# A change to a kernel

A Trainium2 kernel in raw Bass. Each change is traced through the code before it is run; then its result is given, and at the end why.

## The inputs

From the reference program:

~~~python
kernel_name = 'mk_adj_resnorm_d4_adj_r2_76e7c8'
~~~

The reference program's inputs, by name, type and shape:

~~~text
x: float32 [2048, 128]
adj: float32 [2048, 2048]
L0_gnn_W1: float32 [64, 128]
L0_gnn_W2: float32 [64, 64]
L0_gnn_W3: float32 [64, 128]
L0_gnn_U1: float32 [2, 128, 128]
L0_gnn_U2: float32 [2, 128, 128]
L0_gnn_ln_g: float32 [128]
L0_gnn_ln_b: float32 [128]
L1_gnn_gat_W: float32 [3, 128, 128]
L1_gnn_gat_a: float32 [3, 256, 1]
L1_gnn_edge_Wih: float32 [384, 128]
L1_gnn_edge_Whh: float32 [384, 128]
L1_gnn_edge_bih: float32 [384]
L1_gnn_edge_bhh: float32 [384]
L1_gnn_node_Wih: float32 [384, 128]
L1_gnn_node_Whh: float32 [384, 128]
L1_gnn_node_bih: float32 [384]
L1_gnn_node_bhh: float32 [384]
L2_gnn_W: float32 [128, 128]
L2_gnn_b: float32 [128]
L3_gnn_W: float32 [128, 128]
L3_gnn_B: float32 [128]
~~~

## The kernel

This version passes the check below. Parts that the changes do not touch are left out, as marked.

~~~python
import concourse.bass as bass
from concourse import mybir
from contextlib import ExitStack, contextmanager
F32 = mybir.dt.float32
BF16 = mybir.dt.bfloat16
I32 = mybir.dt.int32
ALU = mybir.AluOpType
ACT = mybir.ActivationFunctionType
AX = mybir.AxisListType
P = 128
N = 2048
D = 128
T = N // P
HEADS = 3
DA = 64
STEPS = 2
HALF = T // 2
TOP_P = 0.9
BIG = 9.0e15
EPS = 1e-5
ALPHA = 0.2
TINY = 1e-18
ONE_BITS = 127 * 2 ** 23
RANGE_BITS = 2 ** 27
LAST_STEP = 512
ACT_TILES = 6
DVE_TILES = T - ACT_TILES
GROUP = ACT_TILES // 2
SEARCH = 18
assert RANGE_BITS == LAST_STEP * 2 ** SEARCH and N * 2.0 ** -16 < 1 - TOP_P
class Steps:
    def __init__(self, eng, sem):
        self.eng, self.sem, self.base, self.n = eng, sem, 0, 0
    def mark(self, ins):
        ins.then_inc(self.sem, 1)
        self.n += 1
    def wait(self):
        self.eng.wait_ge(self.sem, self.base + self.n)
    def link(self, ins):
        self.mark(ins)
        self.wait()
    @contextmanager
    def loop(self, start, end, per):
        base, n = self.base, self.n
        with self.eng.Fori(start, end) as i:
            self.base, self.n = (i - start if start else i) * per + (base + n), 0
            yield i
            assert self.n == per, (self.n, per)
        self.base, self.n = base, n + (end - start) * per
def build(nc, x, adj, adj_t, adj_diag, w1t, w2t, w3t, u1t, u2t, ln_g, ln_b, gat_w, gat_wt, gat_a,
          gru_w, gru_b, l2_w, l2_b, l3_w, l3_b, out):
    ctx = ExitStack()
    with ctx:
        def sb(name, shape, dt=F32):
            return ctx.enter_context(nc.sbuf_tensor(name, shape, dt))
        def sem(name):
            return ctx.enter_context(nc.semaphore(name))
        arena = sb("arena", [P, 49184])
        def at(word, *shape):
            n = 1
            for s in shape:
                n *= s
            v = arena[:, word:word + n]
            if len(shape) == 2:
                v = v.rearrange("p (a b) -> p a b", b=shape[1])
            if len(shape) == 3:
                v = v.rearrange("p (a b c) -> p a b c", b=shape[1], c=shape[2])
            return v
        def at16(word, *shape):
            n = 1
            for s in shape:
                n *= s
            v = arena[:, word:word + n // 2].bitcast(BF16)
            if len(shape) == 2:
                v = v.rearrange("p (a b) -> p a b", b=shape[1])
            return v
        probs = at(0, T, N)
# ... lines 78 to 80 left out
        scratch16 = [at16(32768 + 1024 * b, N) for b in range(2)]
# ... lines 82 to 99 left out
        guess = [at(17408, N), at(19456, N)]
        quot = [at(21504, N), at(23552, N)]
        ns_t = at(25600, N)
        pm_t = [at(27648, N), at(29696, N)]
# ... lines 104 to 128 left out
        ga, gw = sb("ga", [P, 2 * HEADS]), sb("gw", [P, HEADS * D])
        gwt = at(46080, HEADS, D)
        w_l2, w_l3 = sb("w_l2", [P, D]), sb("w_l3", [P, D])
        b_l2, b_l3 = sb("b_l2", [P, D]), sb("b_l3", [P, D])
        def stat(name, n=T, dt=F32):
            return sb(name, [P, n], dt)
        diag = stat("diag")
        neg_max, mass_all, target = stat("neg_max"), stat("mass_all"), stat("target")
        half_mass, half_max = stat("half_mass", 2 * T), [stat(f"half_max{b}", 2) for b in range(2)]
        low, trial, high = stat("low", dt=I32), stat("trial", dt=I32), stat("high", dt=I32)
        mass, under, mass_high = stat("mass"), stat("under", dt=I32), stat("mass_high")
        minus_step, minus_half = stat("minus_step", 1), stat("minus_half", 1)
        neg_trial, excess, signs = [stat(c, ACT_TILES) for c in ("neg_trial", "excess", "signs")]
        room = stat("room")
        row_sum, row_inv = stat("row_sum"), stat("row_inv")
        q_block = [sb(f"q_block{b}", [P, P]) for b in range(2)]
        s_sum, s_mean, s_var, s_sd, s_inv, s_new = [stat("ln_" + c) for c in ("sum", "mean", "var", "sd", "inv", "new")]
        u12 = stat("u12", 2 * HEADS)
        top = [[stat(f"top{b}{m}", 1) for m in range(2)] for b in range(3)]
        neg_top = [stat(f"neg_top{b}", 1) for b in range(3)]
        denom = [[stat(f"denom{b}{m}", 1) for m in range(2)] for b in range(3)]
        denom_all, denom_inv = stat("denom_all", 2 * HEADS), stat("denom_inv", 1)
        near_diag, diag_safe = stat("near_diag"), stat("diag_safe")
        d_inv, minus_one, tiny = stat("d_inv"), stat("minus_one", 1), stat("tiny", 1)
        near_dram = nc.dram_tensor("near_weights", (T, P, T, P), F32, kind="Internal").ap()
        wide = [ctx.enter_context(nc.psum_tensor(f"wide{b}", [P, N], F32)) for b in range(2)]
        def bank(b, n):
            return wide[b // 4][:, 512 * (b % 4):512 * (b % 4) + n]
        w_in, x_in_sem, gat_in, gru_in, out_done = sem("w_in"), sem("x_in_sem"), sem("gat_in"), sem("gru_in"), sem("out_done")
        consts = sem("consts")
        v_steps, p_steps = sem("v_steps"), sem("p_steps")
        node_rows = sem("node_rows")
        turned_ps, turned_sb = sem("turned_ps"), sem("turned_sb")
# ... lines 162 to 165 left out
        dropped, kept_ready, half_ps, half_sb = sem("dropped"), sem("kept_ready"), sem("half_ps"), sem("half_sb")
        a_ps, a_slots = sem("a_ps"), sem("a_slots")
        u_ps, z_done = sem("u_ps"), sem("z_done")
        searched, trials, act_mass = sem("searched"), [sem("trials0"), sem("trials1")], [sem("act_mass0"), sem("act_mass1")]
        a_steps = sem("a_steps")
        var_ready, sd_ready = sem("var_ready"), sem("sd_ready")
        layer_in = sem("layer_in")
        h_split = sem("h_split")
        c4_in = [sem(f"c4_in{b}") for b in range(4)]
        guess_ready, resid_ready, quot_slots, sens_ready, cut_done = [sem(c) for c in ("guess_ready", "resid_ready", "quot_slots", "sens_ready", "cut_done")]
        near_out = [sem("near_out0"), sem("near_out1")]
        diag_inv, diag_sens = sem("diag_inv"), sem("diag_sens")
        no_diag, size_ready, squared = sem("no_diag"), sem("size_ready"), sem("squared")
        masks, p1_ps, p1_slots = sem("masks"), sem("p1_ps"), sem("p1_slots")
        hT_ps, hT_sb = sem("hT_ps"), sem("hT_sb")
        u12_ps, u12_rep, e_ps, e_copied, e_done = sem("u12_ps"), sem("u12_rep"), sem("e_ps"), sem("e_copied"), sem("e_done")
        hw_ps, hw_sb = sem("hw_ps"), sem("hw_sb")
        row_in = sem("row_in")
        g_chunk_in = [sem("g_chunk_in0"), sem("g_chunk_in1")]
        row_ready, chunk_ready, edges, g_scores, g_exp, g_sum = sem("row_ready"), sem("chunk_ready"), sem("edges"), sem("g_scores"), sem("g_exp"), sem("g_sum")
        g_turned, g_mult, g_ps, g_used = sem("g_turned"), sem("g_mult"), sem("g_ps"), sem("g_used")
        sup_done, gT_ps, gT_sb = sem("sup_done"), sem("gT_ps"), sem("gT_sb")
        gru_ps, gru_rz, gru_cand, gru_tanh, gru_slots = sem("gru_ps"), sem("gru_rz"), sem("gru_cand"), sem("gru_tanh"), sem("gru_slots")
        y_ready, yT_ps, yT_sb = sem("y_ready"), sem("yT_ps"), sem("yT_sb")
        c2_in = [sem("c2_in0"), sem("c2_in1")]
# ... lines 191 to 196 left out
        W_LOADS = 16
        @block.sync
        def _(sp):
# ... lines 200 to 205 left out
            def stream(src, dst, loaded, used, uses, before=0):
                for b in range(2):
                    sp.dma_start(dst[b], src[b]).then_inc(loaded[b], 16)
                with sp.Fori(1, T // 2) as i:
                    for b in range(2):
                        for u, (per, base) in zip(used, uses):
                            sp.wait_ge(u, (i * 2 + (b - 1)) * per + base)
                        sp.dma_start(dst[b], src[bass.ds(i * 2 + b, 1)].rearrange("a p t c -> p (a t) c")
                                     ).then_inc(loaded[b], 16)
# ... lines 215 to 224 left out
            def near_and_next(i, b, more):
                sp.wait_ge(cut_done, i * 4 + (b + 1))
                sp.dma_start(near_dram[bass.ds(i * 4 + b, 1)].rearrange("a p t c -> p (a t c)"), quot[b % 2]).then_inc(near_out[b % 2], 16)
                if more:
                    sp.wait_ge(p1_ps, i * 4 + (b + 1))
                    sp.dma_start(chunk4[b], adj_t[bass.ds(i * 4 + (b + 4), 1)].rearrange("a p t c -> p (a t) c")).then_inc(c4_in[b], 16)
# ... lines 231 to 262 left out
        def _(pe):
            def turn(dst, src, done):
                for t in range(T):
                    mm = nc.tensor.transpose(dst[:, P * t:P * t + P], src[:, t, 0:D], ident[:, :])
                mm.then_inc(done, 1)
# ... lines 268 to 331 left out
            with pe.Fori(0, T // 4) as i:
                for b4 in range(4):
                    b = b4 % 2
                    pe.wait_ge(no_diag, i * 4 + (b4 + 1))
                    pe.wait_ge(p1_slots, i * 4 + (b4 + 1))
                    for j in range(T):
# ... lines 338 to 362 left out
            for t in range(T):
                if t >= 8:
                    pe.wait_ge(hw_sb, t - 7)
                nc.tensor.matmul(bank(t % 8, HEADS * D), h_t[:, P * t:P * t + P], gw[:, :], start=True, stop=True).then_inc(hw_ps, 1)
            pe.wait_ge(hw_sb, T)
            def turn_head(i, g):
                s = g % 3
                pe.wait_ge(g_sum, i * (2 * HEADS) + (g + 1))
                for j in range(T):
                    mm = nc.tensor.transpose(wide[0][:, P * j:P * j + P], scores[s][0][:, P * j:P * j + P], ident[:, :])
                mm.then_inc(g_turned, 1)
            def multiply_head(i, g):
                pe.wait_ge(g_mult, i * (2 * HEADS) + (g + 1))
                pe.wait_ge(g_used, i * (2 * HEADS) + (g + 1))
                k = g % HEADS
                for j in range(T):
                    mm = nc.tensor.matmul(bank(4 + g % 2, D), turned[g % 2][:, j, :], hw[:, j, D * k:D * k + D], start=(j == 0), stop=(j == T - 1))
                mm.then_inc(g_ps, 1)
            def turn_after(i, g):
                pe.wait_ge(g_mult, i * (2 * HEADS) + g)
                turn_head(i, g)
# ... lines 384 to 400 left out
            for c, gates_t in enumerate((ns_t, sup_t)):
                for t in range(T):
# ... lines 403 to 408 left out
                    nc.tensor.matmul(ps[:, 0:2 * D], h_t[:, ts], gru_ws[:, 2 * c + 1, 0:2 * D], start=False, stop=False)
                    nc.tensor.matmul(ps[:, 3 * D:4 * D], h_t[:, ts], gru_ws[:, 2 * c + 1, 2 * D:3 * D], start=False, stop=True).then_inc(gru_ps, 1)
            pe.wait_ge(y_ready, 1)
            turn(wide[1], y, yT_ps)
# ... lines 413 to 430 left out
            pe.wait_ge(msg_sb, 1)
            with pe.Fori(0, T // 2) as i:
                for b in range(2):
                    pe.wait_ge(c3_in[b], i * 16 + 16)
# ... lines 435 to 439 left out
        def _(act):
            copy = nc.scalar.copy
            def flat(a):
                return a.rearrange("p t c -> p (t c)")
            ast = Steps(act, a_steps)
            act.sem_inc(a_steps, 1)
            ast.n = 1
            act.sem_inc(exp_slots, 4)
            act.sem_inc(r_slots, 2)
# ... lines 449 to 451 left out
            for n in range(STEPS):
# ... lines 453 to 457 left out
                copy(k_t, wide[1][:, :]).then_inc(k_sb, 1)
                with act.Fori(0, T // 2) as i:
                    for b in range(2):
                        act.wait_ge(row_max, i * 2 + (T * n + b + 1))
                        t = i * 2 + b
                        for s in range(2):
                            half = slice(N // 2 * s, N // 2 * s + N // 2)
                            nc.scalar.activation(probs[:, bass.ds(t, 1), half], wide[b][:, half], ACT.Exp, bias=neg_max[:, bass.ds(t, 1)],
                                                 accum_out=half_mass[:, bass.ds(i * 4 + 2 * b + s, 1)]).then_inc(exp_slots, 1)
                def masses(it):
                    for g in range(2):
                        act.wait_ge(trials[g], it + ((SEARCH + 1) * n + 1))
                        for a in range(GROUP * g, GROUP * g + GROUP):
                            e = probs[:, DVE_TILES + a, :]
                            for m, (fn, acc) in enumerate(((ACT.Relu, excess), (ACT.Sign, signs))):
                                act.wait_ge(a_steps, ast.base + ast.n - 1)
                                ast.mark(nc.scalar.activation(act_scratch[m], e, fn, bias=neg_trial[:, a:a + 1],
                                                              accum_out=acc[:, a:a + 1]))
                        ast.wait()
                        act.sem_inc(act_mass[g], 1)
                def r_copy(t, b):
                    act.wait_ge(r_ps, t + (T * n + 1))
                    if n == 0:
                        copy(row_sum[:, bass.ds(t, 1)], bank(b, D + 1)[:, D:D + 1])
                    copy(r_new[:, bass.ds(t, 1), :], bank(b, D)).then_inc(r_slots, 1)
                with ast.loop(0, T // 2, 4 * ACT_TILES) as i:
                    for b in range(2):
                        masses(i * 2 + b)
                        r_copy(i * 2 + b, b)
                for it in range(T, SEARCH):
                    masses(it)
                act.wait_ge(searched, n + 1)
                with act.Fori(0, T // 2) as i:
                    for b in range(2):
                        for s in range(2):
                            act.wait_ge(half_ps, i * 4 + (2 * T * n + 2 * b + s + 1))
                            copy(kept_t[s], wide[0][:, 1024 * s:1024 * s + 1024]).then_inc(half_sb, 1)
                        act.wait_ge(a_ps, i * 2 + (T * n + b + 1))
                        copy(probs[:, bass.ds(i * 2 + b, 1), 0:D + 1], bank(4 + b, D + 1)).then_inc(a_slots, 1)
                act.wait_ge(turned_ps, 2 + 2 * n)
                copy(xf_t, wide[0][:, :]).then_inc(turned_sb, 1)
                act.wait_ge(turned_ps, 3 + 2 * n)
                copy(xa_t, wide[1][:, :]).then_inc(turned_sb, 1)
            def root(k):
                act.wait_ge(var_ready, k + 1)
                nc.scalar.activation(s_sd[:, :], s_var[:, :], ACT.Sqrt).then_inc(sd_ready, 1)
            root(0)
            root(1)
            act.sem_inc(p1_slots, 2)
            act.wait_ge(diag_inv, 1)
            ast.link(nc.scalar.activation(near_diag[:, :], near_diag[:, :], ACT.Square, bias=minus_one[:, :]))
            nc.scalar.activation(near_diag[:, :], near_diag[:, :], ACT.Exp, scale=-2.0).then_inc(diag_sens, 1)
            def inverse(i, b4):
                b = b4 % 2
                act.wait_ge(size_ready, i * 4 + (b4 + 1))
                act.wait_ge(quot_slots, i * 4 + (b4 + 1))
                ast.link(nc.scalar.activation(guess[b], size[b], ACT.Ln, bias=tiny[:, :]))
                nc.scalar.activation(guess[b], guess[b], ACT.Exp, scale=-1.0).then_inc(guess_ready, 1)
            def decay(i, b4):
                b = b4 % 2
                act.wait_ge(squared, i * 4 + (b4 + 1))
                nc.scalar.activation(quot[b], quot[b], ACT.Exp, scale=-2.0).then_inc(sens_ready, 1)
            def sums(i, b4):
                b = b4 % 2
                act.wait_ge(p1_ps, i * 4 + (b4 + 1))
                cs = bass.ds(i * (4 * P) + P * b4, P)
                copy(ns_t[:, cs], bank(b, P))
                copy(pm_t[0][:, cs], bank(b, 2 * P)[:, P:2 * P])
                copy(pm_t[1][:, cs], bank(b, 3 * P)[:, 2 * P:3 * P]).then_inc(p1_slots, 1)
            inverse(0, 0)
            for b4 in range(1, 4):
                inverse(0, b4)
                decay(0, b4 - 1)
                sums(0, b4 - 1)
            with ast.loop(1, T // 4, 4) as i:
                for b4 in range(4):
                    inverse(i, b4)
                    for f in (decay, sums):
                        if b4:
                            f(i, b4 - 1)
                        else:
                            f(i - 1, 3)
            decay(T // 4 - 1, 3)
            sums(T // 4 - 1, 3)
            act.wait_ge(hT_ps, 1)
            copy(h_t, wide[0][:, :]).then_inc(hT_sb, 1)
            for b in range(2):
# ... lines 545 to 548 left out
            for t in range(T):
                act.wait_ge(hw_ps, t + 1)
                copy(hw[:, t, :], bank(t % 8, HEADS * D)).then_inc(hw_sb, 1)
            with act.Fori(0, T // 2) as i:
                for b in range(2):
                    for k in range(HEADS):
                        s = (HEADS * b + k) % 3
                        act.wait_ge(g_scores, i * (2 * HEADS) + (HEADS * b + k + 1))
                        for m in range(2):
                            nc.scalar.activation(scores[s][m], scores[s][m], ACT.Exp, bias=neg_top[s][:, :],
                                                 accum_out=denom[s][m][:, :]).then_inc(g_exp, 1)
            act.wait_ge(gT_ps, 1)
            copy(sup_t, wide[0][:, :]).then_inc(gT_sb, 1)
# ... lines 562 to 582 left out
            act.sem_inc(o3_slots, 2)
            with act.Fori(0, T // 2) as i:
                for b in range(2):
                    act.wait_ge(o3_ps, i * 2 + (b + 1))
                    copy(l3_out[:, bass.ds(i * 2 + b, 1), :], bank(b, D)).then_inc(o3_slots, 1)
            root(4)
        @block.gpsimd
        def _(pool):
            pool.sem_inc(kept_ready, 1)
            pool.memset(ident[:, :], 0.0).then_inc(p_steps, 1)
            pool.wait_ge(p_steps, 1)
            pool.affine_select(out=ident[:, :], in_=ident[:, :], compare_op=ALU.not_equal, fill=1.0, base=0,
                               pattern=[[-1, P]], channel_multiplier=1).then_inc(consts, 1)
            pool.memset(not_ident[:, :], 1.0).then_inc(p_steps, 1)
            pool.wait_ge(p_steps, 2)
            pool.affine_select(out=not_ident[:, :], in_=not_ident[:, :], compare_op=ALU.not_equal, fill=0.0, base=0,
                               pattern=[[-1, P]], channel_multiplier=1).then_inc(consts, 1)
            pool.memset(ones[:, :], 1.0)
            pool.memset(minus_one[:, :], -1.0)
            pool.memset(tiny[:, :], TINY)
            pool.memset(xa[:, :, D:D + 1], 1.0)
            pool.memset(xf[:, :, D:D + 1], 1.0).then_inc(consts, 1)
            for n in range(STEPS):
                with pool.Fori(0, T // 2) as i:
                    for b in range(2):
                        pool.wait_ge(dropped, i * 2 + (T * n + b + 1))
                        pool.wait_ge(a_slots, i * 2 + (T * n + b + 1))
                        nc.gpsimd.tensor_tensor(kept[b], probs[:, bass.ds(i * 2 + b, 1), :].rearrange("p a n -> p (a n)"), csum,
                                                ALU.subtract).then_inc(kept_ready, 1)
            pool.wait_ge(consts, 3)
            def cleared(i, b4):
                pool.wait_ge(c4_in[b4], i * 16 + 16)
                d = chunk4[b4][:, bass.ds(i * 4 + b4, 1), :]
                nc.gpsimd.tensor_tensor(d, d, not_ident[:, :].rearrange("p (a c) -> p a c", a=1), ALU.mult).then_inc(no_diag, 1)
            def residual(i, b4):
                pool.wait_ge(guess_ready, i * 4 + (b4 + 1))
                nc.gpsimd.tensor_tensor(size[b4 % 2], size[b4 % 2], guess[b4 % 2], ALU.mult).then_inc(resid_ready, 1)
            def square(i, b4):
                pool.wait_ge(quot_slots, i * 4 + (b4 + 3))
                nc.gpsimd.tensor_tensor(quot[b4 % 2], quot[b4 % 2], quot[b4 % 2], ALU.mult).then_inc(squared, 1)
            def p1_work(i, first, last):
                for b4 in range(4):
                    if b4 < 2:
                        cleared(i, b4 + 2)
                    elif not last:
                        cleared(i + 1, b4 - 2)
                    residual(i, b4)
                    if b4:
                        square(i, b4 - 1)
                    elif not first:
                        square(i - 1, 3)
            cleared(0, 0)
            cleared(0, 1)
            p1_work(0, True, False)
            with pool.Fori(1, T // 4 - 1) as i:
                p1_work(i, False, False)
            p1_work(T // 4 - 1, False, True)
            square(T // 4 - 1, 3)
            def row_cleared(i, b):
                pool.wait_ge(row_in, i * 32 + (16 * b + 16))
                d = row[:, bass.ds(i * (2 * P) + P * b, P)]
                nc.gpsimd.tensor_tensor(d, d, not_ident[:, :], ALU.mult).then_inc(row_ready, 1)
            def chunk_cleared(i, b):
                pool.wait_ge(g_chunk_in[b], i * 16 + 16)
                d = chunk[b][:, bass.ds(i * 2 + b, 1), :]
                nc.gpsimd.tensor_tensor(d, d, not_ident[:, :].rearrange("p (a c) -> p a c", a=1), ALU.mult).then_inc(chunk_ready, 1)
            def g_sums(i, last):
                for b in range(2):
                    for k in range(HEADS):
                        g, s = HEADS * b + k, (HEADS * b + k) % 3
                        pool.wait_ge(g_exp, i * (4 * HEADS) + 2 * (g + 1))
                        nc.gpsimd.tensor_tensor(denom_all[:, g:g + 1], denom[s][0][:, :], denom[s][1][:, :], ALU.add)
                        nc.gpsimd.tensor_tensor(scores[s][0], scores[s][0], scores[s][1], ALU.add).then_inc(g_sum, 1)
                        if k == 0:
                            chunk_cleared(i, b)
                        if k == 1 and b == 0:
                            row_cleared(i, 1)
                        if k == 1 and b == 1 and not last:
                            row_cleared(i + 1, 0)
            row_cleared(0, 0)
            with pool.Fori(0, T // 2 - 1) as i:
                g_sums(i, False)
            g_sums(T // 2 - 1, True)
        @block.vector
        def _(dve):
            st = Steps(dve, v_steps)
            v = nc.vector
            link = st.link
            def over_cols(s):
                return s[:, :].rearrange("p (t o) -> p t o", o=1).to_broadcast([P, T, D])
            def rows(a):
                return a.rearrange("p a n -> p (a n)")
            dve.wait_ge(w_in, 16 * W_LOADS)
            for n in range(STEPS):
# ... lines 677 to 679 left out
                def pair(i, stage):
                    for b in range(2):
                        for s in range(2):
                            dve.wait_ge(logits, i * 4 + (2 * T * n + 2 * b + s + 1))
                            st.mark(v.tensor_reduce(half_max[b][:, s:s + 1], wide[b][:, N // 2 * s:N // 2 * s + N // 2], AX.X, ALU.max))
                        st.wait()
                        v.tensor_reduce(neg_max[:, bass.ds(i * 2 + b, 1)], half_max[b][:, :], AX.X, ALU.max, negate=True).then_inc(row_max, 1)
                        if stage:
                            v.tensor_copy(q_block[b][:, :], q_t[:, bass.ds(i * (2 * P) + P * (b + 2), P)]).then_inc(q_staged, 1)
                with st.loop(0, T // 2 - 1, 4) as i:
                    pair(i, True)
                pair(T // 2 - 1, False)
                dve.wait_ge(exp_slots, 2 * T * (n + 1) + 4)
                link(v.tensor_reduce(mass_all[:, :], half_mass[:, :].rearrange("p (t s) -> p t s", s=2), AX.X, ALU.add))
                v.tensor_scalar(target[:, :], mass_all[:, :], TOP_P, None, ALU.mult)
                v.memset(minus_step[:, :], -float(RANGE_BITS // 2))
                v.memset(minus_half[:, :], -float(RANGE_BITS // 4))
                v.memset(mass_high[:, :], 0.0)
                link(v.memset(trial[:, :], ONE_BITS - RANGE_BITS // 2))
                def negate(g):
                    c = slice(GROUP * g, GROUP * g + GROUP)
                    v.tensor_scalar(neg_trial[:, c], trial[:, DVE_TILES:T][:, c].bitcast(F32), -1.0, None, ALU.mult).then_inc(trials[g], 1)
                def move(c, keep_mass=False):
                    link(v.tensor_tensor(under[:, c], mass[:, c], target[:, c], ALU.is_lt))
                    st.mark(v.scalar_tensor_tensor(out=trial[:, c], in0=under[:, c], scalar=minus_step[:, 0:1], in1=trial[:, c], op0=ALU.mult, op1=ALU.add))
                    if keep_mass:
                        st.mark(v.copy_predicated(mass_high[:, c], under[:, c], mass[:, c]))
                    st.wait()
                    link(v.tensor_scalar(trial[:, c], trial[:, c], minus_half[:, 0:1], None, ALU.subtract))
                for g in range(2):
                    negate(g)
                with st.loop(0, SEARCH, DVE_TILES + 2 * 5 + 4 + 2) as it:
                    for t in range(DVE_TILES):
                        dve.wait_ge(v_steps, st.base + st.n - 1)
                        st.mark(v.scalar_tensor_tensor(out=scratch16[t % 2], in0=probs[:, t, :], scalar=trial[:, t:t + 1].bitcast(F32),
                                                       in1=probs[:, t, :], op0=ALU.is_gt, op1=ALU.mult, accum_out=mass[:, t:t + 1]))
                        if t % (DVE_TILES // 2) == DVE_TILES // 2 - 1:
                            g = t // (DVE_TILES // 2)
                            a, c = slice(GROUP * g, GROUP * g + GROUP), slice(DVE_TILES + GROUP * g, DVE_TILES + GROUP * g + GROUP)
                            dve.wait_ge(act_mass[g], it + (SEARCH * n + 1))
                            link(v.scalar_tensor_tensor(out=signs[:, a], in0=signs[:, a], scalar=float(N), in1=trial[:, c].bitcast(F32),
                                                        op0=ALU.add, op1=ALU.mult))
                            link(v.scalar_tensor_tensor(out=mass[:, c], in0=signs[:, a], scalar=0.5, in1=excess[:, a], op0=ALU.mult, op1=ALU.add))
                            move(c)
                            negate(g)
                    c = slice(0, DVE_TILES)
                    move(c, keep_mass=True)
                    st.mark(v.tensor_copy(minus_step[:, :], minus_half[:, :]))
                    link(v.tensor_scalar(minus_half[:, :], minus_half[:, :], 0.5, None, ALU.mult))
                v.tensor_scalar(low[:, :], trial[:, :], float(-(LAST_STEP // 2)), None, ALU.add)
                link(v.tensor_scalar(high[:, :], trial[:, :], float(LAST_STEP // 2), None, ALU.add))
                for t in range(DVE_TILES, T):
                    dve.wait_ge(v_steps, st.base + st.n - 1)
                    st.mark(v.scalar_tensor_tensor(out=scratch16[t % 2], in0=probs[:, t, :], scalar=high[:, t:t + 1].bitcast(F32), in1=probs[:, t, :],
                                                   op0=ALU.is_gt, op1=ALU.mult, accum_out=mass_high[:, t:t + 1]))
                st.wait()
                link(v.tensor_tensor(room[:, :], target[:, :], mass_high[:, :], ALU.subtract))
                dve.wait_ge(r_slots, T * (n + 1) + 2)
                if n == 0:
                    link(v.tensor_scalar(row_inv[:, :], row_sum[:, :], 1.0, None, ALU.add))
                    link(v.reciprocal(row_inv[:, :], row_inv[:, :]))
                link(v.tensor_tensor(r_new, r_new, xf[:, :, 0:D], ALU.add))
                v.tensor_tensor(xf[:, :, 0:D], r_new, over_cols(row_inv), ALU.mult).then_inc(searched, 1)
                with st.loop(0, T, 4) as t:
                    e = rows(probs[:, bass.ds(t, 1), :])
                    link(v.scalar_tensor_tensor(out=e, in0=e, scalar=low[:, bass.ds(t, 1)].bitcast(F32), in1=e, op0=ALU.is_ge, op1=ALU.mult))
                    link(v.scalar_tensor_tensor(out=bound, in0=e, scalar=high[:, bass.ds(t, 1)].bitcast(F32), in1=e, op0=ALU.is_le, op1=ALU.mult))
                    dve.wait_ge(kept_ready, t + (T * n + 1))
                    link(v.memset(csum[:, 0:1], 0.0))
                    link(v.tensor_tensor_scan(csum[:, 1:N], bound[:, 0:N - 1], bound[:, 0:N - 1], 0.0, ALU.add, ALU.bypass))
                    v.scalar_tensor_tensor(out=csum, in0=csum, scalar=room[:, bass.ds(t, 1)], in1=bound, op0=ALU.is_ge, op1=ALU.mult).then_inc(dropped, 1)
                dve.wait_ge(a_slots, T * (n + 1) + 2)
                sums = probs[:, :, D:D + 1].rearrange("p t o -> p (t o)")
                link(v.scalar_tensor_tensor(out=mass[:, :], in0=mass_all[:, :], scalar=1e-12, in1=sums, op0=ALU.mult, op1=ALU.max))
                link(v.reciprocal(mass[:, :], mass[:, :]))
                v.tensor_tensor(xa[:, :, 0:D], probs[:, :, 0:D], over_cols(mass), ALU.mult).then_inc(node_rows, 1)
                dve.wait_ge(u_ps, n + 1)
                v.tensor_tensor(z, z, wide[0][:, :].rearrange("p (t d) -> p t d", d=D), ALU.add).then_inc(z_done, 1)
            def layer_norm(k, src, dst, done=None):
                link(v.tensor_reduce(s_sum[:, :], src, AX.X, ALU.add))
                link(v.tensor_scalar(s_mean[:, :], s_sum[:, :], 1.0 / D, None, ALU.mult))
                link(v.tensor_tensor(tmp, src, over_cols(s_mean), ALU.subtract))
                link(v.tensor_tensor(tmp2, tmp, tmp, ALU.mult))
                link(v.tensor_reduce(s_sum[:, :], tmp2, AX.X, ALU.add))
                v.tensor_scalar(s_var[:, :], s_sum[:, :], 1.0 / D, EPS, ALU.mult, ALU.add).then_inc(var_ready, 1)
                dve.wait_ge(sd_ready, k + 1)
                inverse_root()
                last = v.tensor_tensor(dst, tmp, over_cols(s_inv), ALU.mult)
                if done is None:
                    link(last)
                else:
                    last.then_inc(done, 1)
            def inverse_root():
                link(v.reciprocal(s_inv[:, :], s_sd[:, :]))
                link(v.tensor_tensor(s_new[:, :], s_inv[:, :], s_inv[:, :], ALU.mult))
                link(v.tensor_tensor(s_new[:, :], s_new[:, :], s_var[:, :], ALU.mult))
                link(v.tensor_scalar(s_new[:, :], s_new[:, :], -0.5, 1.5, ALU.mult, ALU.add))
                link(v.tensor_tensor(s_inv[:, :], s_inv[:, :], s_new[:, :], ALU.mult))
# ... lines 778 to 795 left out
            def size_of(i, b4):
                dve.wait_ge(no_diag, i * 4 + (b4 + 1))
                dve.wait_ge(quot_slots, i * 4 + (b4 + 1))
                v.tensor_scalar(size[b4 % 2].bitcast(I32), chunk4[b4].rearrange("p t c -> p (t c)").bitcast(I32), 0x7FFFFFFF, None, ALU.bitwise_and).then_inc(size_ready, 1)
            def signs_of(i, b4):
                dve.wait_ge(p1_slots, i * 4 + (b4 + 1))
                v.tensor_scalar(mask[b4 % 2][:, :, 0:P], chunk4[b4], 0.0, None, ALU.is_gt)
                v.tensor_scalar(mask[b4 % 2][:, :, P:2 * P], chunk4[b4], 0.0, None, ALU.is_lt).then_inc(masks, 1)
            def quotient(i, b4, first=False):
                b = b4 % 2
                dve.wait_ge(guess_ready, i * 4 + (b4 + 1))
                if not first:
                    dve.wait_ge(near_out[b], i * 32 + 16 * (b4 // 2))
                link(v.scalar_tensor_tensor(out=quot[b], in0=chunk4[b4].rearrange("p t c -> p (t c)"), scalar=1.0, in1=guess[b],
                                            op0=ALU.subtract, op1=ALU.mult))
                dve.wait_ge(resid_ready, i * 4 + (b4 + 1))
                v.scalar_tensor_tensor(out=quot[b], in0=size[b], scalar=2.0, in1=quot[b], op0=ALU.subtract, op1=ALU.mult).then_inc(quot_slots, 1)
            def cutoff(i, b4):
                b = b4 % 2
                dve.wait_ge(sens_ready, i * 4 + (b4 + 1))
                v.scalar_tensor_tensor(out=quot[b], in0=chunk4[b4].rearrange("p t c -> p (t c)"), scalar=1.0, in1=quot[b],
                                       op0=ALU.is_lt, op1=ALU.mult).then_inc(cut_done, 1)
            def p1_work(i, first, last):
                for b4 in range(4):
                    if b4 < 3:
                        size_of(i, b4 + 1)
                    elif not last:
                        size_of(i + 1, 0)
                    signs_of(i, b4)
                    quotient(i, b4, first=first and b4 < 2)
                    if b4:
                        cutoff(i, b4 - 1)
                    elif not first:
                        cutoff(i - 1, 3)
# ... lines 830 to 841 left out
            def masked(i, g):
                k, s = g % HEADS, g % 3
                if k == 0:
                    dve.wait_ge(row_ready, i * 2 + (g // HEADS + 1))
                    st.mark(v.tensor_scalar(no_edge[0], row, 0.0, -BIG, ALU.is_le, ALU.mult))
                    link(v.tensor_scalar(no_edge[1], row, 0.0, -BIG, ALU.is_ge, ALU.mult))
                    v.sem_inc(edges, 1)
                for m in range(2):
                    st.mark(v.tensor_tensor_reduce(scores[s][m], no_edge[m], e_rows[:, 2 * k + m, :], 1.0, -3.0e38, ALU.add, ALU.max, top[s][m][:, :]))
                st.wait()
                link(v.tensor_tensor(top[s][0][:, :], top[s][0][:, :], top[s][1][:, :], ALU.max))
                v.tensor_scalar(neg_top[s][:, :], top[s][0][:, :], -1.0, None, ALU.mult).then_inc(g_scores, 1)
            def weighted(i, g):
                b = g // HEADS
                if g % HEADS == 0:
                    dve.wait_ge(chunk_ready, i * 2 + (b + 1))
                dve.wait_ge(g_turned, i * (2 * HEADS) + (g + 1))
                v.tensor_tensor(turned[g % 2], wide[0][:, :].rearrange("p (t c) -> p t c", c=P), chunk[b], ALU.mult).then_inc(g_mult, 1)
            def normalised(i, g):
                dve.wait_ge(g_ps, i * (2 * HEADS) + (g + 1))
                dve.wait_ge(g_used, i * (2 * HEADS) + (g + 2))
                link(v.reciprocal(denom_inv[:, :], denom_all[:, g:g + 1]))
                dst, ps = rows(support[:, bass.ds(i * 2 + g // HEADS, 1), :]), bank(4 + g % 2, D)
                if g % HEADS == 0:
                    v.tensor_scalar(dst, ps, denom_inv[:, 0:1], None, ALU.mult).then_inc(g_used, 1)
                else:
                    v.scalar_tensor_tensor(out=dst, in0=ps, scalar=denom_inv[:, 0:1], in1=dst, op0=ALU.mult, op1=ALU.add).then_inc(g_used, 1)
            def before(i, g):
                return (i, g) if g >= 0 else (i - 1, g + 2 * HEADS)
# ... lines 871 to 886 left out
            dve.wait_ge(g_used, T * HEADS + 2)
            v.tensor_scalar(support, support, 1.0 / HEADS, None, ALU.mult).then_inc(sup_done, 1)
            for c, dst in enumerate((edge_out, node_out)):
                with st.loop(0, T // 4, 12) as i:
# ... lines 891 to 906 left out
            dve.sem_inc(a2_sb, 2)
            v.tensor_scalar(s_var[:, :], row_sum[:, :], 1.0, None, ALU.add).then_inc(deg_ready, 1)
            dve.wait_ge(deg_sd, 1)
            inverse_root()
# ... lines 911 to 930 left out
_INS = ["x", "adj", "adj_t", "adj_diag", "w1t", "w2t", "w3t", "u1t", "u2t", "ln_g", "ln_b", "gat_w", "gat_wt", "gat_a",
# ... lines 932 to 942 left out
    def padded(w):
        return np.pad(w, [(0, P - w.shape[0]), (0, P - w.shape[1])])
# ... lines 945 to 960 left out
def kernel(**inputs):
# ... lines 962 to 967 left out
    for name, a in laid.items():
        arrays[f"in_{name}"] = a
        args.append(nc.dram_tensor(f"in_{name}", a.shape, mybir.dt.from_np(a.dtype), kind="ExternalInput").ap())
    args.append(nc.dram_tensor("out_rows", (P, T, D), F32, kind="ExternalOutput").ap())
# ... lines 972 to 975 left out
~~~

## The check

Each version is built for the chip and then run in the instruction-level simulator with its race detector on. The run must end, and the outputs must be finite and agree with the reference within bounds. A version can fail by a data race, a semaphore race, a deadlock, NaN or inf, wrong values, a read of memory that it has not written, or a refusal by the build. The simulator fills memory that was never written with NaN and refuses most reads of bytes that still belong to an earlier tile.

## Change 1, to the kernel above

~~~diff
--- before.py
+++ after.py
@@ -23,9 +23,8 @@
 ONE_BITS = 127 * 2 ** 23
 RANGE_BITS = 2 ** 27
 LAST_STEP = 512
-ACT_TILES = 6
-DVE_TILES = T - ACT_TILES
-GROUP = ACT_TILES // 2
+ACT_TILES = 3
+DVE_TILES = HALF - ACT_TILES
 SEARCH = 18
 assert RANGE_BITS == LAST_STEP * 2 ** SEARCH and N * 2.0 ** -16 < 1 - TOP_P
 class Steps:
@@ -138,7 +137,7 @@
         low, trial, high = stat("low", dt=I32), stat("trial", dt=I32), stat("high", dt=I32)
         mass, under, mass_high = stat("mass"), stat("under", dt=I32), stat("mass_high")
         minus_step, minus_half = stat("minus_step", 1), stat("minus_half", 1)
-        neg_trial, excess, signs = [stat(c, ACT_TILES) for c in ("neg_trial", "excess", "signs")]
+        neg_trial, excess, signs = [stat(c, 2 * ACT_TILES) for c in ("neg_trial", "excess", "signs")]
         room = stat("room")
         row_sum, row_inv = stat("row_sum"), stat("row_inv")
         q_block = [sb(f"q_block{b}", [P, P]) for b in range(2)]
@@ -175,7 +174,7 @@
         guess_ready, resid_ready, quot_slots, sens_ready, cut_done = [sem(c) for c in ("guess_ready", "resid_ready", "quot_slots", "sens_ready", "cut_done")]
         near_out = [sem("near_out0"), sem("near_out1")]
         diag_inv, diag_sens = sem("diag_inv"), sem("diag_sens")
-        no_diag, size_ready, squared = sem("no_diag"), sem("size_ready"), sem("squared")
+        no_diag, size_ready = sem("no_diag"), sem("size_ready")
         masks, p1_ps, p1_slots = sem("masks"), sem("p1_ps"), sem("p1_slots")
         hT_ps, hT_sb = sem("hT_ps"), sem("hT_sb")
         u12_ps, u12_rep, e_ps, e_copied, e_done = sem("u12_ps"), sem("u12_rep"), sem("e_ps"), sem("e_copied"), sem("e_done")
@@ -467,8 +466,8 @@
                 def masses(it):
                     for g in range(2):
                         act.wait_ge(trials[g], it + ((SEARCH + 1) * n + 1))
-                        for a in range(GROUP * g, GROUP * g + GROUP):
-                            e = probs[:, DVE_TILES + a, :]
+                        for a in range(ACT_TILES * g, ACT_TILES * g + ACT_TILES):
+                            e = probs[:, HALF * g + DVE_TILES + a - ACT_TILES * g, :]
                             for m, (fn, acc) in enumerate(((ACT.Relu, excess), (ACT.Sign, signs))):
                                 act.wait_ge(a_steps, ast.base + ast.n - 1)
                                 ast.mark(nc.scalar.activation(act_scratch[m], e, fn, bias=neg_trial[:, a:a + 1],
@@ -480,7 +479,7 @@
                     if n == 0:
                         copy(row_sum[:, bass.ds(t, 1)], bank(b, D + 1)[:, D:D + 1])
                     copy(r_new[:, bass.ds(t, 1), :], bank(b, D)).then_inc(r_slots, 1)
-                with ast.loop(0, T // 2, 4 * ACT_TILES) as i:
+                with ast.loop(0, T // 2, 8 * ACT_TILES) as i:
                     for b in range(2):
                         masses(i * 2 + b)
                         r_copy(i * 2 + b, b)
@@ -515,7 +514,8 @@
                 nc.scalar.activation(guess[b], guess[b], ACT.Exp, scale=-1.0).then_inc(guess_ready, 1)
             def decay(i, b4):
                 b = b4 % 2
-                act.wait_ge(squared, i * 4 + (b4 + 1))
+                act.wait_ge(quot_slots, i * 4 + (b4 + 3))
+                ast.link(nc.scalar.activation(quot[b], quot[b], ACT.Square))
                 nc.scalar.activation(quot[b], quot[b], ACT.Exp, scale=-2.0).then_inc(sens_ready, 1)
             def sums(i, b4):
                 b = b4 % 2
@@ -529,7 +529,7 @@
                 inverse(0, b4)
                 decay(0, b4 - 1)
                 sums(0, b4 - 1)
-            with ast.loop(1, T // 4, 4) as i:
+            with ast.loop(1, T // 4, 8) as i:
                 for b4 in range(4):
                     inverse(i, b4)
                     for f in (decay, sums):
@@ -617,27 +617,18 @@
             def residual(i, b4):
                 pool.wait_ge(guess_ready, i * 4 + (b4 + 1))
                 nc.gpsimd.tensor_tensor(size[b4 % 2], size[b4 % 2], guess[b4 % 2], ALU.mult).then_inc(resid_ready, 1)
-            def square(i, b4):
-                pool.wait_ge(quot_slots, i * 4 + (b4 + 3))
-                nc.gpsimd.tensor_tensor(quot[b4 % 2], quot[b4 % 2], quot[b4 % 2], ALU.mult).then_inc(squared, 1)
-            def p1_work(i, first, last):
+            def p1_work(i, last):
                 for b4 in range(4):
                     if b4 < 2:
                         cleared(i, b4 + 2)
                     elif not last:
                         cleared(i + 1, b4 - 2)
                     residual(i, b4)
-                    if b4:
-                        square(i, b4 - 1)
-                    elif not first:
-                        square(i - 1, 3)
             cleared(0, 0)
             cleared(0, 1)
-            p1_work(0, True, False)
-            with pool.Fori(1, T // 4 - 1) as i:
-                p1_work(i, False, False)
-            p1_work(T // 4 - 1, False, True)
-            square(T // 4 - 1, 3)
+            with pool.Fori(0, T // 4 - 1) as i:
+                p1_work(i, False)
+            p1_work(T // 4 - 1, True)
             def row_cleared(i, b):
                 pool.wait_ge(row_in, i * 32 + (16 * b + 16))
                 d = row[:, bass.ds(i * (2 * P) + P * b, P)]
@@ -696,41 +687,84 @@
                 v.memset(minus_half[:, :], -float(RANGE_BITS // 4))
                 v.memset(mass_high[:, :], 0.0)
                 link(v.memset(trial[:, :], ONE_BITS - RANGE_BITS // 2))
+                def columns(g):
+                    return (slice(HALF * g, HALF * g + HALF), slice(HALF * g + DVE_TILES, HALF * g + HALF),
+                            slice(ACT_TILES * g, ACT_TILES * g + ACT_TILES))
+                def settled(k):
+                    dve.wait_ge(v_steps, st.base + st.n - k)
                 def negate(g):
-                    c = slice(GROUP * g, GROUP * g + GROUP)
-                    v.tensor_scalar(neg_trial[:, c], trial[:, DVE_TILES:T][:, c].bitcast(F32), -1.0, None, ALU.mult).then_inc(trials[g], 1)
-                def move(c, keep_mass=False):
-                    link(v.tensor_tensor(under[:, c], mass[:, c], target[:, c], ALU.is_lt))
-                    st.mark(v.scalar_tensor_tensor(out=trial[:, c], in0=under[:, c], scalar=minus_step[:, 0:1], in1=trial[:, c], op0=ALU.mult, op1=ALU.add))
-                    if keep_mass:
-                        st.mark(v.copy_predicated(mass_high[:, c], under[:, c], mass[:, c]))
-                    st.wait()
-                    link(v.tensor_scalar(trial[:, c], trial[:, c], minus_half[:, 0:1], None, ALU.subtract))
+                    cols, act_cols, a = columns(g)
+                    v.tensor_scalar(neg_trial[:, a], trial[:, act_cols].bitcast(F32), -1.0, None, ALU.mult).then_inc(trials[g], 1)
+                def tile_mass(h, k):
+                    t = HALF * h + k
+                    settled(1)
+                    st.mark(v.scalar_tensor_tensor(out=scratch16[(h + k) % 2], in0=probs[:, t, :], scalar=trial[:, t:t + 1].bitcast(F32),
+                                                   in1=probs[:, t, :], op0=ALU.is_gt, op1=ALU.mult, accum_out=mass[:, t:t + 1]))
+                def tally(g, it):
+                    cols, act_cols, a = columns(g)
+                    dve.wait_ge(act_mass[g], it + (SEARCH * n + 1))
+                    st.mark(v.scalar_tensor_tensor(out=signs[:, a], in0=signs[:, a], scalar=float(N), in1=trial[:, act_cols].bitcast(F32),
+                                                   op0=ALU.add, op1=ALU.mult))
+                def compare(g):
+                    cols, act_cols, a = columns(g)
+                    settled(1)
+                    link(v.scalar_tensor_tensor(out=mass[:, act_cols], in0=signs[:, a], scalar=0.5, in1=excess[:, a], op0=ALU.mult, op1=ALU.add))
+                    st.mark(v.tensor_tensor(under[:, cols], mass[:, cols], target[:, cols], ALU.is_lt))
+                def lower(g):
+                    cols, act_cols, a = columns(g)
+                    settled(1)
+                    st.mark(v.scalar_tensor_tensor(out=trial[:, cols], in0=under[:, cols], scalar=minus_step[:, 0:1], in1=trial[:, cols],
+                                                   op0=ALU.mult, op1=ALU.add))
+                    st.mark(v.copy_predicated(mass_high[:, cols], under[:, cols], mass[:, cols]))
+                def lift(g):
+                    cols, act_cols, a = columns(g)
+                    settled(1)
+                    link(v.tensor_scalar(trial[:, cols], trial[:, cols], minus_half[:, 0:1], None, ALU.subtract))
+                    negate(g)
+                def sweep(h, it=None):
+                    g = 1 - h
+                    tile_mass(h, 0)
+                    if it is not None:
+                        tally(g, it)
+                    tile_mass(h, 1)
+                    if it is not None:
+                        compare(g)
+                    tile_mass(h, 2)
+                    if it is not None:
+                        lower(g)
+                    tile_mass(h, 3)
+                    if it is not None:
+                        lift(g)
+                    tile_mass(h, 4)
+                def halve_steps():
+                    st.mark(v.tensor_copy(minus_step[:, :], minus_half[:, :]))
+                    link(v.tensor_scalar(minus_half[:, :], minus_half[:, :], 0.5, None, ALU.mult))
+                assert DVE_TILES == 5
                 for g in range(2):
                     negate(g)
-                with st.loop(0, SEARCH, DVE_TILES + 2 * 5 + 4 + 2) as it:
-                    for t in range(DVE_TILES):
-                        dve.wait_ge(v_steps, st.base + st.n - 1)
-                        st.mark(v.scalar_tensor_tensor(out=scratch16[t % 2], in0=probs[:, t, :], scalar=trial[:, t:t + 1].bitcast(F32),
-                                                       in1=probs[:, t, :], op0=ALU.is_gt, op1=ALU.mult, accum_out=mass[:, t:t + 1]))
-                        if t % (DVE_TILES // 2) == DVE_TILES // 2 - 1:
-                            g = t // (DVE_TILES // 2)
-                            a, c = slice(GROUP * g, GROUP * g + GROUP), slice(DVE_TILES + GROUP * g, DVE_TILES + GROUP * g + GROUP)
-                            dve.wait_ge(act_mass[g], it + (SEARCH * n + 1))
-                            link(v.scalar_tensor_tensor(out=signs[:, a], in0=signs[:, a], scalar=float(N), in1=trial[:, c].bitcast(F32),
-                                                        op0=ALU.add, op1=ALU.mult))
-                            link(v.scalar_tensor_tensor(out=mass[:, c], in0=signs[:, a], scalar=0.5, in1=excess[:, a], op0=ALU.mult, op1=ALU.add))
-                            move(c)
-                            negate(g)
-                    c = slice(0, DVE_TILES)
-                    move(c, keep_mass=True)
-                    st.mark(v.tensor_copy(minus_step[:, :], minus_half[:, :]))
-                    link(v.tensor_scalar(minus_half[:, :], minus_half[:, :], 0.5, None, ALU.mult))
+                sweep(0)
+                sweep(1, 0)
+                sweep(0, 0)
+                halve_steps()
+                sweep(1, 1)
+                with st.loop(0, SEARCH // 2 - 1, 2 * (2 * (DVE_TILES + 6) + 2)) as i:
+                    for it in (1, 2):
+                        sweep(0, i * 2 + it)
+                        halve_steps()
+                        sweep(1, i * 2 + (it + 1))
+                st.wait()
+                tally(1, SEARCH - 1)
+                st.wait()
+                compare(1)
+                st.wait()
+                lower(1)
+                st.wait()
+                lift(1)
                 v.tensor_scalar(low[:, :], trial[:, :], float(-(LAST_STEP // 2)), None, ALU.add)
                 link(v.tensor_scalar(high[:, :], trial[:, :], float(LAST_STEP // 2), None, ALU.add))
-                for t in range(DVE_TILES, T):
+                for k, t in enumerate([t for t in range(T) if t % HALF >= DVE_TILES]):
                     dve.wait_ge(v_steps, st.base + st.n - 1)
-                    st.mark(v.scalar_tensor_tensor(out=scratch16[t % 2], in0=probs[:, t, :], scalar=high[:, t:t + 1].bitcast(F32), in1=probs[:, t, :],
+                    st.mark(v.scalar_tensor_tensor(out=scratch16[k % 2], in0=probs[:, t, :], scalar=high[:, t:t + 1].bitcast(F32), in1=probs[:, t, :],
                                                    op0=ALU.is_gt, op1=ALU.mult, accum_out=mass_high[:, t:t + 1]))
                 st.wait()
                 link(v.tensor_tensor(room[:, :], target[:, :], mass_high[:, :], ALU.subtract))
~~~

### Trace

1. The diff, hunk by hunk.
   - Constants: `ACT_TILES` is 3 per half, `DVE_TILES = HALF - ACT_TILES` is 5, `GROUP` goes.
   - `neg_trial`, `excess` and `signs` take width `2 * ACT_TILES` = 6.
   - Semaphore `squared` goes.
   - ACT `masses`: new probs tile index, and loop per `8 * ACT_TILES`.
   - ACT `decay`: waits `quot_slots`, adds a Square with `ast.link`; loop per becomes 8.
   - Pool: `square` removed, `p1_work` re-looped.
   - DVE search: two halves alternated in `sweep`, software-pipelined, then a tail; the `mass_high` pass takes tiles with `t % HALF >= DVE_TILES`.

2. Sizes and indices. In `masses`, g=0 has a=0..2, so tiles 5, 6, 7; g=1 has a=3..5, so 8+5+a-3 = 13, 14, 15. `columns(g)` gives act columns 5:8 and 13:16, with a 0:3 and 3:6. They agree, and width 6 is unchanged. The last pass visits 5, 6, 7, 13, 14, 15, the same set. No printed line still names `GROUP` or `squared`; omitted lines are not judged.

3. Step counts. ACT: 2 groups × 3 tiles × 2 functions = 12 per `masses`, two per trip = 24 = 8·3. DVE sweep: 5 tile marks, `tally` 1, `compare` 2, `lower` 2, `lift` 1 = 11. Two sweeps and `halve_steps` (2) make 24; a trip does that twice, 48. The constant is 2·(2·11+2) = 48, so the builder's assert holds. Near-weights loop on ACT: four inverse links plus four decay links = 8, equal.

4. Does every half get all 18 moves, with the right step size? `sweep(0)`: half 0 masses for trial 0. `sweep(1,0)` moves half 0, it 0. `sweep(0,0)` moves half 1, it 0. Then halve. `sweep(1,1)` moves half 0, it 1, with the halved step. Trip i=0: `sweep(0,1)` moves half 1 it 1, halve, `sweep(1,2)` half 0 it 2, `sweep(0,2)`, halve, `sweep(1,3)`. Trip i=3: 7, 8, 8, 9. Trip i=7: `sweep(0,15)`, `sweep(1,16)`, `sweep(0,16)`, `sweep(1,17)`. The tail moves half 1 for it 17. Half 0 gets 0..17, half 1 gets 0..17. Halvings: 1+16 = 17, so move 17 uses the 17th halving, as in the old loop, whose 18th was never used by a move. Values match.

5. Semaphores `trials` and `act_mass`. Each g gets one initial negate and 18 from `lift`: 19 per n, matching `(SEARCH + 1) * n`. `act_mass[g]` receives 18 per n. First trips: `sweep(1,0)` waits `act_mass[0]` ≥ 1; ACT needs only `trials[0]` ≥ 1, already posted. ACT's masses(1), g=0, needs 2, posted by `lift(0)` in that sweep. Last: the tail waits `act_mass[1]` ≥ 18, and ACT's g=1 there needs `trials[1]` ≥ 18, posted by `sweep(0,16)`. No circular wait.

6. Are the relaxed waits enough inside a sweep? The skill's VectorE page says a same-engine read after write needs a semaphore, so each pair is checked.
   - `tally` is marked, then tile 1 is marked; `compare` has `settled(1)`, so all but tile 1 are done and `signs` is ready. Its first instruction is linked, so `mass` is ready for `under`, including the previous sweep's fifth tile.
   - `under`, then tile 2, then `lower` with `settled(1)`: `under` has landed.
   - `lower` marks the trial update and `copy_predicated`; tile 3 comes next; `lift` with `settled(1)` leaves only tile 3 open, so `trial` is ready. `lift` links before `negate`.
   - `halve_steps` follows `lift`'s link, so readers of `minus_step` and `minus_half` have finished; its copy reads `minus_half` before the next instruction rewrites it. Can the rewrite overtake that read? The VectorE page says the next op does not start until the pipe empties, and that an instruction that is not held starts earlier. The pair stands unchanged in order and operands, with no added overlap.

7. Do the tile passes touch the other half? `tile_mass(h,k)` reads `trial[t]` and writes `mass[t]` in half h, while the moves touch half g = 1-h: columns 0:8 against 8:16, disjoint bytes. Half h's trial was linked by `lift` one sweep earlier, and the same link covers `compare` and `copy_predicated`, the readers of `mass`. Scratch slots: sweep 0 uses 0,1,0,1,0, sweep 1 uses 1,0,1,0,1, so the slot always alternates across the seam, and `settled(1)` at a tile proves the tile two back done. That holds.

8. Cross-engine reuse. `negate(g)` rewrites `neg_trial` after `tally` saw `act_mass[g]`, which ACT posts after `ast.wait()`. ACT rewrites `signs` and `excess` only after the `trials[g]` that follows the linked `compare`. The unmarked `negate` reads `trial`; the next `lower(g)` comes after an `act_mass[g]` which needed that negate's increment. After the search, the in-place change to `probs` follows `act_mass[1]` ≥ 18, posted after ACT's last read.

9. `mass_high` now takes all 8 columns of a half, act columns included. These are initialised to 0.0, and `mass` there is written by the linked instruction in `compare` before `copy_predicated`. The exact pass later overwrites act columns, after `lift`'s link. DVE columns keep the old rule.

10. ACT Square. Wait `quot_slots` ≥ i·4+b4+3: with two starting slots, the value after quotient (0,0) is 3, matching decay(0,0). The starting increment lies in omitted lines, but `inverse` and the old `square` use the same base. Square reads and writes SBUF fp32 in place, legal on ScalarE; Exp is behind `ast.link`, so its input has landed. The pages list Square among the functions with ULP budget 1, so accuracy is kept. Exp without a bias argument already exists, so the operand form is known.

11. Could moving `square` off Pool create a cycle? ACT order: inverse(0,0), inverse(0,1), decay(0,0). decay(0,0) needs quotient(0,0), which needs guess (0,0) and Pool residual(0,0); Pool does cleared(0,2), residual(0,0), neither waiting on ACT beyond the guess. DVE size_of(0,2) needs `quot_slots` 3. Pool's cleared(1,0) waits for a load that needs `cut_done` ≥ 1, from cutoff(0,0), after decay(0,0). Before cutoff(0,1), DVE does quotient(0,2), which needs residual(0,2), behind cleared(1,0) only. Pool's cleared(1,1) needs `cut_done` 2, available without residual(0,3). Trip i repeats this shift. At the end, Pool i=3 has no clears for a next trip, and ACT's decay(3,3) needs `quot_slots` 18 = 2+16, which quotient(3,3) supplies.

12. Removed Pool ordering. Did anything depend on Pool finishing `square`? residual(b4) writes `size[b]` after `guess_ready`, posted after the Ln read it; quotient waits `resid_ready`; `size_of` waits `quot_slots`. `quot[b]` is rewritten by quotient only after DVE's own cutoff two chunks back and `near_out`. Pool loop 0..2 plus the last trip 3 covers all 16 residuals and, with cleared(0,0) and cleared(0,1) ahead of the loop, all 16 clears.

13. Weighing. No fault followed from any step. The riskiest new access is `lift` reading `trial` after only `settled(1)`; tile 3's mark after `lower` closes it. Leftover doubt lies in omitted lines and race-detector granularity. The forecast is a pass.

Verdict before the run: it passes the check (chance of passing: 89 in 100).

### Result

The version passed the check.

## Why change 1 passed

A near version failed with a data race:

~~~text
RaceCondition: Single-core race (core 0)
WRITE(arena) without proper synchronization with prior op WRITE(arena) which is DVE instruction #543, but this WRITE is only synchronized with DVE instructions through #542.
[cut]
~~~

From that version to this one:

~~~diff
--- before.py
+++ after.py
@@ -763,7 +763,7 @@
                 v.tensor_scalar(low[:, :], trial[:, :], float(-(LAST_STEP // 2)), None, ALU.add)
                 link(v.tensor_scalar(high[:, :], trial[:, :], float(LAST_STEP // 2), None, ALU.add))
-                for t in [t for t in range(T) if t % HALF >= DVE_TILES]:
+                for k, t in enumerate([t for t in range(T) if t % HALF >= DVE_TILES]):
                     dve.wait_ge(v_steps, st.base + st.n - 1)
-                    st.mark(v.scalar_tensor_tensor(out=scratch16[t % 2], in0=probs[:, t, :], scalar=high[:, t:t + 1].bitcast(F32), in1=probs[:, t, :],
+                    st.mark(v.scalar_tensor_tensor(out=scratch16[k % 2], in0=probs[:, t, :], scalar=high[:, t:t + 1].bitcast(F32), in1=probs[:, t, :],
                                                    op0=ALU.is_gt, op1=ALU.mult, accum_out=mass_high[:, t:t + 1]))
                 st.wait()
~~~

The place where the near version breaks is the exact pass that refills `mass_high` for the ACT columns. Before the change its tiles were the consecutive 10 to 15, so `scratch16[t % 2]` alternated by itself. With `DVE_TILES` 5 and `HALF` 8 the tiles are 5, 6, 7, 13, 14, 15.

Each instruction first waits for `st.base + st.n - 1`, which leaves the latest marked instruction open. From the code, the rule is that two neighbours may never share a scratch buffer. Indexing by `t % 2` gives 1, 0, 1, 1, 0, 1, so tiles 7 and 13 would both write buffer 1 with the first still open. `scratch16[k % 2]` over `enumerate` gives 0, 1, 0, 1, 0, 1, and the wait proves the write two back complete.

The near version differs only there. Its message reports a WRITE against a prior DVE WRITE in `arena`, #543, synchronized only through #542: a gap of one. The message does not name the tiles; 7 and 13 are the likely pair, being the only equal neighbours.

The sweeps obey the same rule through `scratch16[(h + k) % 2]`, and the `link` in the last `lift(1)` settles the search's writes before the pass starts. How the near version behaves on a chip was not run.

The trace in hindsight. The pass was reached by sound counts, but the access on which the near version failed was not tested. Step 2 listed tiles 5, 6, 7, 13, 14, 15 and stopped at the set, without writing out `k % 2`; step 7 applied the scratch rule to the sweeps alone. Step 13 therefore named `lift` reading `trial`, which is safe, as the riskiest access. The recounts hold: 11 marks a sweep, 24, 48, 17 halvings, 18 moves per half.

Steps 10 and 11 rested on two starting increments of `quot_slots` in lines left out. The pass supports that inference, and settles in the simulator the doubt about race-detector granularity.

To carry over. When a tile list stops being consecutive and each wait leaves one instruction open, write out the scratch index for every tile, including the jump, and check that no two neighbours share a buffer.
